# A change to a kernel

A Trainium2 kernel in raw Bass. Each change is traced through the code before it is run; then its result is given, and at the end why.

## The inputs

From the reference program:

~~~python
kernel_name = 'mk_lm_tower_d1_tok_ids768_r4_87e100'
~~~

The reference program's inputs, by name, type and shape:

~~~text
x: int32 [8, 1024]
mask_BS_i2_0: int32 [8, 1024]
L0_tok_token_table: float32 [8000, 192]
L0_tok_segm_table: float32 [3, 192]
L0_attn_qkv_weight: float32 [576, 192]
L0_attn_proj_weight: float32 [192, 192]
L0_ffn_w1: float32 [768, 192]
L0_ffn_b1: float32 [768]
L0_ffn_alpha_w1: float32 [768]
L0_ffn_alpha_a1: float32 [192]
L0_ffn_w2: float32 [192, 768]
L0_ffn_b2: float32 [192]
L0_ffn_alpha_w2: float32 [192]
L0_ffn_alpha_a2: float32 [768]
~~~

## The kernel

This version passes the check below.

~~~python
from contextlib import ExitStack
import concourse.bass as bass
from concourse import mybir
F32 = mybir.dt.float32
F16 = mybir.dt.float16
BF16 = mybir.dt.bfloat16
I32 = mybir.dt.int32
ALU = mybir.AluOpType
ACT = mybir.ActivationFunctionType
X = mybir.AxisListType.X
P = 128
B, SEQ = 8, 1024
C = 192
H, D = 12, 16
HID = 768
TB = SEQ // P
TH = TB // 2
NQ = TH * P
HALVES = 2 * B
KC = C // 2
HB = HID // P
KP = 2 * C // P
WB = 3 * C // KC
GH = 4
HG = H // GH
VE = D + 1
VW = H * VE + 2 * D - VE
GROUPS = 2 * H
UNITS = HG * TB
EPS = 1e-5
QN, QP = -8.0, 7.0
GELU_CLIP = 10.0
ROUND = 1.5 * 2.0 ** 23
MAGIC = float(0x5F3759DF)
QK_SCALE = 64.0
H_SCALE = 1024.0
W_TOP = 8192.0
SCORE_SCALE = D ** -0.5 / QK_SCALE ** 2
PLAN = """
; Y0
Y1 ; Y2 w0 z0
Y3 F0 ; F1
F2 ; F3 G0
G1 P0 ; G2
G3 H0 ; H1
H2 ; H3 l0
W0 W1 W2 ;
W3 W4 W5 ; R0 m0 N0
;
;
; I0 I1
I2 I3 A0 ; A1 A2
A3 ; B0 X0 X1 B1 X2 X3 r0 B2 X4 X5 r1 B3 C0 C1 C2 C3 r2 r3 S0 n0 n1
;
;
; x0
; D0
E0 n2 ; D1
x1 E1 n3 ;
; D2
E2 x2 ; D3
E3 x3 x4 x5 ;
"""
JOB_KINDS = "ABCDEFGHIWXY"
UNIT_WORK = [[[(w[0], int(w[1])) for w in half.split()] for half in line.split(";")]
             for line in PLAN.strip().split("\n")]
UNIT_WORK += [[[], []]] * (UNITS - len(UNIT_WORK))
JOBS = [w for unit in UNIT_WORK for part in unit for w in part if w[0] in JOB_KINDS]
X_UNIT = next(u for u, unit in enumerate(UNIT_WORK) if ("X", 0) in unit[0] + unit[1])
FIRST_PLAN = """
P0 R0 N0 A0 A1 A2 A3 v0 P0' R0' N0' B0 B1 r0 B2 r1 B3 r2 C0 C1 r3 C2 C3 S0
A0' A1' A2' A3' B0' B1' n0 n1 r0' r1' D0 E0 n2 B2' D1 E1 n3 B3' r2' C0' D2 E2 r3' D3 E3 S0'
n0' n1' C1' C2' C3' D0' E0' n2' D1' E1' n3' D2' E2' D3' E3'
"""
FIRST_WORK = [(w[0], int(w[1]), -1 if w[2:] else -2) for w in FIRST_PLAN.split()]
FIRST_GATHERED = range(3, 4)
GATHERED_BEFORE = {0: range(4, 8)}
GATHERED_AFTER = {0: range(8, 13), 1: range(13, HALVES)}
BANKS = 3
IN_TURN = [w for w in JOBS if w[0] not in "XB"]
LAG = {**dict.fromkeys("PNABCDE", 2), **dict.fromkeys("FGHIX", -1), "Y": -2, "W": 0}
PER_HALF = {**dict.fromkeys("ABCDEFGHIY", TH), **dict.fromkeys("XW", HB)}
def job_half(kind, s):
    return s + LAG[kind]
def job_runs(kind, s0):
    return s0 == 0 if kind == "W" else 0 <= job_half(kind, s0) < HALVES
def bank_of(job, s0):
    kind, t = job
    if s0 < 0:
        return jobs_of(s0).index((job, s0)) % BANKS
    return {"X": t % 2, "B": 2}[kind] if kind in "XB" else IN_TURN.index(job) % BANKS
def jobs_of(s0):
    if s0 < 0:
        return [((kind, t), s) for kind, t, s in FIRST_WORK if kind in JOB_KINDS]
    return [(job, s0) for job in JOBS if job_runs(job[0], s0)]
def job_before(job, s0):
    earlier = jobs_of(s0)
    earlier = earlier[:earlier.index((job, s0))]
    if s0 >= 0:
        earlier = jobs_of(s0 - 1) + earlier
    for other, s in reversed(earlier):
        if bank_of(other, s) == bank_of(job, s0):
            return other, s0 - s
    return None
def copied_by_act(kind, part, s0):
    return s0 < 0 and (kind in "ABCD" or (kind, part) == ("E", 1))
def layer(nc, x_tok, x_seg, tok_table, seg_table, w_qkv, w_proj, w1, b1, aw1, aa1, w2, b2, aw2, aa2,
          pos, out):
    ctx = ExitStack()
    with ctx:
        def sb(name, shape, dt=F32):
            return ctx.enter_context(nc.sbuf_tensor(name, shape, dt))
        def sem(name):
            return ctx.enter_context(nc.semaphore(name))
        h_all = sb("h_all", [P, B * TB * C])
        probs = sb("probs", [P, 2, GH, NQ])
        qT = sb("qT", [P, 2, H // 2, SEQ], F16)
        kA = sb("kA", [P, 2, H // 2, SEQ], F16)
        kB = sb("kB", [P, 2, H // 2, SEQ], F16)
        v_sb = sb("v_sb", [P, 2, TB, VW])
        o_nat = sb("o_nat", [P, TH, C])
        oT = sb("oT", [P, TH, 2, P])
        stack = sb("stack", [P, 2, 2, H, 4, D], F16)
        o_sb = sb("o_sb", [P, HG, NQ])
        gelu = sb("gelu", [P, HB, NQ])
        hq = sb("hq", [P, HB, NQ], BF16)
        sq = sb("sq", [P, 2, 2 * C])
        gelu_f = gelu[:].rearrange("p j n -> p (j n)")
        xf = gelu_f[:, 0:TH * C].rearrange("p (t c) -> p t c", c=C)
        y_sb = gelu_f[:, TH * C:2 * TH * C].rearrange("p (t c) -> p t c", c=C)
        hn = y_sb
        h_parts = o_nat[:].rearrange("p t c -> p (t c)").bitcast(F16).rearrange("p (t c) -> p t c", c=2 * C)
        hT = oT[:].rearrange("p t k n -> p (t k n)").bitcast(F16)[:, 0:TH * KP * P].rearrange(
            "p (t m n) -> p t m n", t=TH, m=KP)
        qk = [o_nat[:, 2 * t:2 * t + 2].rearrange("p t c -> p (t c)") for t in range(2)]
        hq_tail = hq[:, HB // 2:HB].rearrange("p j n -> p (j n)").bitcast(F32)
        qk += [hq_tail[:, t * 2 * C:(t + 1) * 2 * C] for t in range(2)]
        start_f = probs[:].rearrange("p a g n -> p (a g n)")
        def qk_at(half0, t):
            at = (half0 * TH + t) * 2 * C
            return start_f[:, at:at + 2 * C] if half0 < 2 else qk[t]
        def squares_at(half0, t):
            at = (2 * TH + t % 2) * 2 * C
            return start_f[:, at:at + 2 * C] if half0 < 2 else sq[:, t % 2]
        xq = sq[:, 1].bitcast(BF16).rearrange("p (t c) -> p t c", c=C)
        stack_f = stack[:].rearrange("p s n h a d -> p (s n h a d)")
        xqT = stack_f[0:KC, 0:2 * NQ].bitcast(BF16).rearrange("p (k n) -> p k n", k=2)
        gelu_f = gelu[:].rearrange("p j n -> p (j n)")
        xf = gelu_f[:, 0:TH * C].rearrange("p (t c) -> p t c", c=C)
        y_sb = gelu_f[:, TH * C:2 * TH * C].rearrange("p (t c) -> p t c", c=C)
        st, mv = sb("st", [P, 2, TH, 6]), sb("mv", [P, 2, TH, 2])
        vn, rn, wn = (sb(n, [P, 2, TH]) for n in ("vn", "rn", "wn"))
        vq, rq, wq_ = (sb(n, [P, TH, GROUPS]) for n in ("vq", "rq", "wq_"))
        ra2 = sb("ra2", [P, TH])
        rsum = sb("rsum", [P, H])
        gate_sb = sb("gate_sb", [P, 1])
        wh, wl = sb("wh", [P, KP, 3 * C], F16), sb("wl", [P, KP - 1, 3 * C], F16)
        wmean = sb("wmean", [P, KP, GROUPS])
        w_top, w_exp, w_scale, w_back = (sb(n, [P, 1]) for n in ("w_top", "w_exp", "w_scale", "w_back"))
        wpT = sb("wpT", [KC, 2, C])
        w1T = sb("w1T", [KC, 2, HID], BF16)
        w2T = sb("w2T", [P, HB, C], BF16)
        a1, ia1, a2, ia2 = (sb(n, [P, 1]) for n in ("a1", "ia1", "a2", "ia2"))
        bound, qlo, qhi = (sb(n, [P, 1]) for n in ("bound", "qlo", "qhi"))
        aw1_sb, iaw1, s1_sb, b1_sb = (sb(n, [P, HB]) for n in ("aw1_sb", "iaw1", "s1_sb", "b1_sb"))
        aw2c, iaw2 = sb("aw2c", [KC, 2]), sb("iaw2", [KC, 2])
        s2_row, b2_row = sb("s2_row", [P, C]), sb("b2_row", [P, C])
        ident = sb("ident", [P, P])
        ident_h = sb("ident_h", [P, P], F16)
        ident_b = sb("ident_b", [P, P], BF16)
        idx = sb("idx", [P, 2, B * TB], I32)
        wq_nat = start_f[0:KC, 0:2 * WB * C].rearrange("p (r c) -> p r c", c=2 * C)
        wp_nat = start_f[0:KC, 2 * WB * C:(2 * WB + 2) * C].rearrange("p (r c) -> p r c", c=C)
        aa1_in = start_f[:, (2 * WB + 2) * C:(2 * WB + 3) * C]
        aa2_in = start_f[:, (2 * WB + 3) * C:(2 * WB + 3) * C + HID]
        wT = qT[:].rearrange("p b i n -> p (b i n)").bitcast(F32)[:, 0:KP * 3 * C].rearrange("p (m c) -> p m c", m=KP)
        top_in = hq[0:KC].rearrange("p j n -> p (j n)").bitcast(F32)
        row_top, row_low, top_row = top_in[:, 0:WB], top_in[:, WB:2 * WB], top_in[:, 2 * WB:2 * WB + P]
        hq_f = hq[:].rearrange("p j n -> p (j n)").bitcast(F32)
        idx_in, idx_f = (hq_f[:, n * 2 * B * TB:(n + 1) * 2 * B * TB].rearrange("p (w b j) -> p w b j", w=2, b=B)
                         for n in (2, 3))
        idx_in = idx_in.bitcast(I32)
        qT_f = qT[:].rearrange("p b i n -> p (b i n)").bitcast(F32)[:, H // 4 * SEQ:H // 2 * SEQ]
        w1_nat = qT_f[:, 0:HB * C].rearrange("p (j c) -> p j c", c=C)
        w2_nat = qT_f[0:KC, HB * C:HB * C + 2 * HID].rearrange("p (r h) -> p r h", h=HID)
        ps_s = ctx.enter_context(nc.psum_tensor("ps_s", [P, GH, NQ], F32))
        ps_o = ctx.enter_context(nc.psum_tensor("ps_o", [P, NQ], F32))
        ps_j = ctx.enter_context(nc.psum_tensor("ps_j", [P, BANKS, 512], F32))
        idx_loaded, w_loaded, aw_loaded = sem("idx_loaded"), sem("w_loaded"), sem("aw_loaded")
        pos_loaded, ffn_loaded = sem("pos_loaded"), sem("ffn_loaded")
        seg_added, tok_added = ([sem(f"{n}{i}") for i in range(2)] for n in ("seg_added", "tok_added"))
        idx_ready, ident_ready = sem("idx_ready"), sem("ident_ready")
        zero_halves = [sem(f"zero_halves{b}") for b in range(2)]
        pool_step, dve_step = sem("pool_step"), sem("dve_step")
        weights_ready = sem("weights_ready")
        top_ready, top_mm = sem("top_ready"), sem("top_mm")
        ones_written, ffn_quantised = sem("ones_written"), sem("ffn_quantised")
        hn_ready, stack_ready, xq_ready, hq_ready = (
            sem(n) for n in ("hn_ready", "stack_ready", "xq_ready", "hq_ready"))
        scores_mm, exp_done, heads_mm, heads_out = (
            sem(n) for n in ("scores_mm", "exp_done", "heads_mm", "heads_out"))
        squared, summed, high_ready = sem("squared"), sem("summed"), sem("high_ready")
        out_ready, stored = sem("out_ready"), sem("stored")
        job_mm = {k: sem(f"{k}_mm") for k in PER_HALF}
        job_out = {k: sem(f"{k}_out") for k in PER_HALF}
        E_odd_out = sem("E_odd_out")
        def out_sems(kind):
            return [job_out["E"], E_odd_out] if kind == "E" else [job_out[kind]]
        def nth(half, t, per):
            return half * per + (t + 1)
        def h_tile(half, t):
            return h_all[:, bass.ds(half * (TH * C) + t * C, C)]
        def bank(job, s0):
            return ps_j[:, bank_of(job, s0), :]
        def bank16(job, s0, dt):
            return bank(job, s0).bitcast(dt)
        def attends(s0):
            return 0 <= s0 < HALVES
        def copies(s0, s, kind, t):
            if kind not in "ABCDEGI":
                return []
            half0 = job_half(kind, s0)
            tile, par = half0 % 2 * TH + t, half0 // 2 % 2
            ps, ps16 = bank((kind, t), s0), bank16((kind, t), s0, BF16 if kind == "I" else F16)
            three = lambda a: a[:, 0:KP * P].rearrange("p (m n) -> p m n", m=KP)
            two = lambda a: a[0:KC, 0:2 * P].rearrange("p (k n) -> p k n", k=2)
            six = lambda a: a[:, 0:H // 2 * P].rearrange("p (i n) -> p i n", n=P)
            here = slice(tile * P, (tile + 1) * P)
            if kind == "A":
                return [(hT[:, t], three(ps16))]
            if kind == "G":
                return [(oT[0:KC, t], two(ps))]
            if kind == "B":
                return [(qk_at(half0, t), ps[:, 0:2 * C])]
            if kind == "C":
                return [(v_sb[:, par, tile, 0:H * VE].rearrange("p (h e) -> p h e", e=VE)[:, :, 0:D],
                         ps[:, 0:C].rearrange("p (h d) -> p h d", d=D))]
            if kind == "D":
                return [(qT[:, par, :, here], six(ps16))]
            if kind == "E":
                return [(kA[0:P // 2, par, :, here], six(ps16[0:P // 2])),
                        (kB[P // 2:P, par, :, here], six(ps16[P // 2:P]))]
            if kind == "I":
                return [(xqT[:, :, t * P:(t + 1) * P], two(ps16))]
        def stack_parts(t):
            for n, (high, low) in enumerate(((slice(0, 2), slice(2, 4)), (slice(0, 4, 2), slice(1, 4, 2)))):
                src = sq[:, t % 2, n * C:(n + 1) * C].rearrange("p (h d) -> p h d", d=D)
                src = src.unsqueeze(2).broadcast_to([P, H, 2, D])
                yield stack[:, t % 2, n, :, high, :], stack[:, t % 2, n, :, low, :], src
        def halfsteps(eng, one):
            for s in range(2):
                one(s, s, s // 2)
            with eng.Fori(0, (B - 2) // 2) as turn:
                for k in range(4):
                    one(2 + k, turn * 4 + (2 + k), turn * 2 + (1 + k // 2))
            for s in range(HALVES - 2, HALVES + 2):
                one(s, s, s // 2)
        block = ctx.enter_context(nc.Block())
        @block.sync
        def _(sp):
            sp.dma_start(idx_in[:, 0], x_tok.rearrange("b (p j) -> p b j", j=TB)).then_inc(idx_loaded, 16)
            sp.dma_start(idx_in[:, 1], x_seg.rearrange("b (p j) -> p b j", j=TB)).then_inc(idx_loaded, 16)
            pos_v = pos.rearrange("(p j) c -> p (j c)", j=TB)
            def load_pos(b):
                sp.dma_start(h_all[:, b * TB * C:(b + 1) * TB * C], pos_v).then_inc(pos_loaded, 16)
                sp.wait_ge(pos_loaded, 16 * (b + 1))
            load_pos(0)
            for n in range(2):
                sp.dma_start(wq_nat[:, :, n * C:(n + 1) * C],
                             w_qkv.rearrange("(r p) c -> p r c", p=KC)).then_inc(w_loaded, 16)
            sp.dma_start(wp_nat, w_proj.rearrange("(r p) c -> p r c", p=KC)).then_inc(w_loaded, 16)
            sp.dma_start(w1_nat, w1.rearrange("(p j) c -> p j c", j=HB)).then_inc(ffn_loaded, 16)
            sp.dma_start(w2_nat, w2.rearrange("(p r) h -> p r h", r=2)).then_inc(ffn_loaded, 16)
            for b in range(1, B):
                load_pos(b)
            def one(s0, s, b):
                if not job_runs("Y", s0):
                    return
                y = job_half("Y", s)
                sp.wait_ge(out_ready, nth(y, 0, 1))
                sp.dma_start(out_rows[:, bass.ds(b - 1, 1), s0 % 2 * TH * C:(s0 % 2 + 1) * TH * C],
                             h_all[:, bass.ds(y * (TH * C), TH * C)]).then_inc(stored, 16)
            out_rows = out.rearrange("b (p j) c -> p b (j c)", j=TB)
            halfsteps(sp, one)
            sp.wait_ge(stored, 16 * HALVES)
        @block.gpsimd
        def _(pool):
            def gather(table, which, half, done):
                for j in range(TH):
                    t = half * TH + j
                    nc.gpsimd.indirect_dma_start(
                        out=h_all[:, t * C:(t + 1) * C], out_offset=None, in_=table,
                        in_offset=bass.IndirectOffsetOnAxis(ap=idx[:, which, t:t + 1], axis=0),
                        compute_op=ALU.add).then_inc(done, 16)
            for m in (ident, ident_h, ident_b):
                nc.gpsimd.memset(m[:], 0.0).then_inc(pool_step, 1)
            for n, m in enumerate((ident, ident_h, ident_b)):
                pool.wait_ge(pool_step, n + 1)
                nc.gpsimd.affine_select(out=m[:], in_=m[:], compare_op=ALU.not_equal, fill=1.0, base=0,
                                        pattern=[[-1, P]], channel_multiplier=1).then_inc(ident_ready, 1)
            def add_segments(half):
                pool.wait_ge(pos_loaded, 16 * (half // 2 + 1))
                gather(seg_table, 1, half, seg_added[half % 2])
            def add_tokens(half):
                pool.wait_ge(seg_added[half % 2], 16 * TH * (half // 2 + 1))
                if half >= 2:
                    pool.wait_ge(tok_added[half % 2], 16 * TH * (half // 2))
                gather(tok_table, 0, half, tok_added[half % 2])
            pool.wait_ge(idx_ready, 1)
            for half in range(2):
                add_segments(half)
            pool.wait_ge(idx_ready, 2)
            for half in range(2):
                add_tokens(half)
            add_segments(2)
            pool.wait_ge(ident_ready, 3)
            nc.gpsimd.memset(kA[P // 2:P, 0].bitcast(F32), 0.0).then_inc(zero_halves[0], 1)
            pool.wait_ge(zero_halves[0], 1)
            nc.gpsimd.memset(kB[0:P // 2, 0].bitcast(F32), 0.0).then_inc(zero_halves[0], 1)
            add_tokens(2)
            def gather_halves(halves):
                if halves:
                    add_segments(halves[0])
                for half in halves:
                    if half + 1 in halves:
                        add_segments(half + 1)
                    add_tokens(half)
            gather_halves(FIRST_GATHERED)
            def square(s0, s):
                if not job_runs("B", s0):
                    return
                half = job_half("B", s)
                for t in range(TH):
                    pool.wait_ge(job_out["B"], nth(half, t, TH))
                    if job_half("B", s0) or t >= 2:
                        pool.wait_ge(summed, half * TH + (t - 1))
                    nc.gpsimd.tensor_tensor(sq[:, t % 2], qk[t], qk[t], ALU.mult).then_inc(squared, 1)
            def split_low(s0, s):
                if not job_runs("D", s0):
                    return
                for t in range(TH):
                    pool.wait_ge(high_ready, nth(job_half("D", s), t, TH))
                    for high, low, src in stack_parts(t):
                        last = nc.gpsimd.tensor_tensor(low, src, high, ALU.subtract)
                    last.then_inc(stack_ready, 1)
            def add_result(s0, s):
                if not job_runs("Y", s0):
                    return
                y = job_half("Y", s)
                pool.wait_ge(job_out["Y"], nth(y, TH - 1, TH))
                nc.gpsimd.tensor_tensor(y_sb, y_sb, b2_row[:].unsqueeze(1).broadcast_to([P, TH, C]),
                                        ALU.add).then_inc(pool_step, 1)
                pool.wait_ge(pool_step, y + 4)
                hv = h_all[:, bass.ds(y * (TH * C), TH * C)]
                nc.gpsimd.tensor_tensor(hv, hv, gelu_f[:, TH * C:2 * TH * C],
                                        ALU.add).then_inc(out_ready, 1)
            def one(s0, s, b):
                gather_halves(GATHERED_BEFORE.get(s0, ()))
                add_result(s0, s)
                square(s0, s)
                split_low(s0, s)
                gather_halves(GATHERED_AFTER.get(s0, ()))
            for s in (-2, -1):
                split_low(s, s)
            halfsteps(pool, one)
        @block.scalar
        def _(act):
            act.dma_start(aa1_in, aa1.unsqueeze(0).broadcast_to([P, C])).then_inc(aw_loaded, 16)
            act.dma_start(aa2_in, aa2.unsqueeze(0).broadcast_to([P, HID])).then_inc(aw_loaded, 16)
            act.dma_start(aw1_sb[:], aw1.rearrange("(p j) -> p j", j=HB)).then_inc(aw_loaded, 16)
            act.dma_start(b1_sb[:], b1.rearrange("(p j) -> p j", j=HB)).then_inc(aw_loaded, 16)
            act.dma_start(aw2c[:], aw2.rearrange("(p r) -> p r", r=2)).then_inc(aw_loaded, 16)
            act.dma_start(s2_row[:], aw2.unsqueeze(0).broadcast_to([P, C])).then_inc(aw_loaded, 16)
            act.dma_start(b2_row[:], b2.unsqueeze(0).broadcast_to([P, C])).then_inc(aw_loaded, 16)
            act.wait_ge(weights_ready, 1)
            def copy_out(s0, s, kind, t):
                for part, (dst, src) in enumerate(copies(s0, s, kind, t)):
                    if not copied_by_act(kind, part, s0):
                        continue
                    half = job_half(kind, s)
                    if kind == "C" and t == 0:
                        act.wait_ge(ones_written, 1)
                    act.wait_ge(job_mm[kind], nth(half, t, TH))
                    scale = w_back[:] if kind in "BC" else 1.0
                    nc.scalar.activation(dst, src, ACT.Copy, scale=scale).then_inc(out_sems(kind)[part], 1)
            def square(s0, s, t):
                half = job_half("B", s)
                act.wait_ge(job_out["B"], nth(half, t, TH))
                if job_half("B", s0) or t >= 2:
                    act.wait_ge(summed, half * TH + (t - 1))
                nc.scalar.activation(squares_at(half, t), qk_at(half, t), ACT.Square).then_inc(squared, 1)
            def gelu_out(s0, s, j):
                half = job_half("X", s)
                act.wait_ge(job_mm["X"], nth(half, j, HB))
                if j == 0 and job_runs("Y", s0):
                    act.wait_ge(out_ready, nth(job_half("Y", s), 0, 1))
                nc.scalar.activation(gelu[:, j], bank(("X", j), s0), ACT.Gelu, bias=b1_sb[:, j:j + 1],
                                     scale=s1_sb[:, j:j + 1]).then_inc(job_out["X"], 1)
            def exps(s0, s, u, pair):
                act.wait_ge(scores_mm, 2 * UNITS * s + (2 * u + pair + 1))
                nc.scalar.activation(probs[:, u % 2, 2 * pair:2 * pair + 2], ps_s[:, 2 * pair:2 * pair + 2],
                                     ACT.Exp, scale=SCORE_SCALE).then_inc(exp_done, 1)
            def one(s0, s, b):
                for u in range(UNITS):
                    if u == X_UNIT and job_runs("X", s0):
                        for j in range(HB):
                            gelu_out(s0, s, j)
                    for pair in range(2):
                        if attends(s0):
                            exps(s0, s, u, pair)
            for kind, t, s in FIRST_WORK:
                copy_out(s, s, kind, t)
                if kind == "B":
                    square(s, s, t)
            halfsteps(act, one)
        @block.vector
        def _(dve):
            steps = {"done": 0, "turns": 0}
            def link(ins):
                steps["done"] += 1
                ins.then_inc(dve_step, 1)
                dve.wait_ge(dve_step, steps["turns"] + steps["done"])
            ts = nc.vector.tensor_scalar
            tt = nc.vector.tensor_tensor
            stt = nc.vector.scalar_tensor_tensor
            def rsqrt(y, v, w):
                link(ts(w.bitcast(I32), v.bitcast(I32), 1, None, ALU.logical_shift_right))
                link(ts(y.bitcast(I32), w.bitcast(I32), -1.0, MAGIC, ALU.mult, ALU.add))
                for _ in range(3):
                    link(stt(out=w, in0=y, scalar=-0.5, in1=y, op0=ALU.mult, op1=ALU.mult))
                    link(tt(w, w, v, ALU.mult))
                    link(stt(out=y, in0=w, scalar=1.5, in1=y, op0=ALU.add, op1=ALU.mult))
            def gate():
                nc.vector.memset(gate_sb[:], 0.0)
            def norm_stats(which, half):
                gate()
                for t in range(TH):
                    last = nc.vector.bn_stats(st[:, which, t], h_tile(half, t))
                link(last)
                gate()
                for t in range(TH):
                    last = nc.vector.bn_aggr(mv[:, which, t], st[:, which, t])
                link(last)
                scale = 1.0 if which else H_SCALE ** -2
                link(ts(vn[:, which], mv[:, which, :, 1], EPS, scale, ALU.add, ALU.mult))
            def norm_roots(s0):
                lo = 0 if job_runs("P", s0) else 1
                hi = 2 if job_runs("H", s0) else 1
                if lo < hi:
                    rsqrt(rn[:, lo:hi], vn[:, lo:hi], wn[:, lo:hi])
            def first_norm(s0, s):
                half = job_half("N", s)
                if job_runs("Y", s0):
                    dve.wait_ge(out_ready, nth(job_half("Y", s), 0, 1))
                if s0 == -1:
                    dve.wait_ge(job_mm["A"], TH)
                for t in range(TH):
                    last = ts(hn[:, t], h_tile(half, t), mv[:, 0, t, 0:1], rn[:, 0, t:t + 1],
                              ALU.subtract, ALU.mult)
                link(last)
                link(nc.vector.tensor_copy(h_parts[:, :, 0:C], hn))
                tt(h_parts[:, :, C:2 * C], hn, h_parts[:, :, 0:C], ALU.subtract).then_inc(hn_ready, 1)
            def quantise(dst, src, tmp, lo, hi):
                link(ts(tmp, src, lo, hi, ALU.max, ALU.min))
                return ts(dst, tmp, ROUND, -ROUND, ALU.add, ALU.add)
            def quantise_ffn():
                dve.wait_ge(ffn_loaded, 16 * 2)
                for nat, ia, n in ((w1_nat, iaw1, HB), (w2_nat, iaw2, 2)):
                    for j in range(n):
                        last = ts(nat[:, j], nat[:, j], ia[:, j:j + 1], None, ALU.mult)
                    link(last)
                    quantise(nat, nat, nat, QN, QP).then_inc(ffn_quantised, 1)
            def squares_sum(s0, s, t):
                half = job_half("B", s)
                dve.wait_ge(squared, nth(half, t, TH))
                nc.vector.tensor_reduce(vq[:, t], squares_at(job_half("B", s0), t).rearrange("p (g d) -> p g d", d=D),
                                        X, ALU.add).then_inc(summed, 1)
            def qk_roots(s0, s):
                dve.wait_ge(summed, nth(job_half("B", s), TH - 1, TH))
                link(ts(vq[:], vq[:], 1.0 / (D * QK_SCALE ** 2), EPS / QK_SCALE ** 2, ALU.mult, ALU.add))
                rsqrt(rq[:], vq[:], wq_[:])
            def split_qk(s0, s, t):
                half, h0 = job_half("D", s), job_half("D", s0)
                g = lambda a: a.rearrange("p (g d) -> p g d", d=D)
                if TH * h0 + t >= 2:
                    dve.wait_ge(stack_ready, half * TH + (t - 1))
                link(tt(g(sq[:, t % 2]), g(qk_at(h0, t)), rq[:, t, 0:GROUPS].unsqueeze(2).broadcast_to([P, GROUPS, D]), ALU.mult))
                if t == 0 and job_runs("X", s0):
                    dve.wait_ge(job_mm["X"], nth(job_half("X", s), HB - 1, HB))
                if TH * h0 + t >= 2:
                    dve.wait_ge(job_mm["E"], half * TH + (t - 1))
                for high, _, src in stack_parts(t):
                    last = nc.vector.tensor_copy(high, src)
                last.then_inc(high_ready, 1)
            def head_outputs(s0, s, group):
                dve.wait_ge(heads_mm, UNITS * s + TB * (group + 1))
                nc.vector.tensor_copy(o_sb[:, group], ps_o[:]).then_inc(heads_out, 1)
            def second_norm(s0, s):
                half = job_half("I", s)
                link(ts(ra2[:], rn[:, 1], ia1[:], None, ALU.mult))
                for t in range(TH):
                    last = ts(xf[:, t], h_tile(half, t), mv[:, 1, t, 0:1], ra2[:, t:t + 1],
                              ALU.subtract, ALU.mult)
                link(last)
                quantise(xq, xf, xf, QN, QP).then_inc(xq_ready, 1)
            def quantise_gelu(s0, s, t):
                dve.wait_ge(job_out["X"], nth(job_half("X", s), t, HB))
                link(ts(gelu[:, t], gelu[:, t], ia2[:], qlo[:], ALU.mult, ALU.max))
                link(ts(gelu[:, t], gelu[:, t], qhi[:], ROUND, ALU.min, ALU.add))
                ts(hq[:, t], gelu[:, t], ROUND, None, ALU.subtract).then_inc(hq_ready, 1)
            def job_result(s0, s, kind, t):
                if not job_runs(kind, s0):
                    return
                half, h0 = job_half(kind, s), job_half(kind, s0)
                job = (kind, t)
                ps = bank(job, s0)
                for part, (dst, src) in enumerate(copies(s0, s, kind, t)):
                    if copied_by_act(kind, part, s0):
                        continue
                    dve.wait_ge(job_mm[kind], nth(half, t, TH))
                    if kind in "BC":
                        last = ts(dst, src, w_back[:], None, ALU.mult)
                    else:
                        last = nc.vector.tensor_copy(dst, src)
                    last.then_inc(out_sems(kind)[part], 1)
                if kind == "W":
                    dve.wait_ge(job_mm["W"], t + 1)
                    if t < 3:
                        nc.vector.tensor_copy(
                            w1T[:, :, 2 * t * P:2 * (t + 1) * P],
                            ps[0:KC, :].rearrange("p (k n) -> p k n", k=2)).then_inc(job_out["W"], 1)
                    else:
                        nc.vector.tensor_copy(
                            w2T[:, 2 * (t - 3):2 * (t - 2)].rearrange("p j (c r) -> p j c r", r=2),
                            ps[:, 0:2 * C].rearrange("p (j r c) -> p j c r", j=2, r=2)).then_inc(job_out["W"], 1)
                if kind == "F":
                    dve.wait_ge(job_mm["F"], nth(half, t, TH))
                    heads = ps[:, 0:H * 2 * D].rearrange("p (h e) -> p h e", e=2 * D)
                    if h0 or t:
                        dve.wait_ge(job_out["F"], half * TH + t)
                    link(nc.vector.reciprocal(rsum[:], heads[:, :, D]))
                    tt(o_nat[:, t].rearrange("p (h d) -> p h d", d=D), heads[:, :, 0:D],
                       rsum[:].unsqueeze(2).broadcast_to([P, H, D]), ALU.mult).then_inc(job_out["F"], 1)
                if kind == "H":
                    dve.wait_ge(job_mm["H"], nth(half, t, TH))
                    tt(h_tile(half, t), ps[:, 0:C], h_tile(half, t), ALU.add).then_inc(job_out["H"], 1)
                    if t == TH - 1:
                        dve.wait_ge(job_out["H"], nth(half, t, TH))
                if kind == "Y":
                    dve.wait_ge(job_mm["Y"], nth(half, t, TH))
                    if h0 >= 1 and t == 0:
                        dve.wait_ge(out_ready, nth(half - 1, 0, 1))
                    tt(y_sb[:, t], ps[:, 0:C], s2_row[:], ALU.mult).then_inc(job_out["Y"], 1)
            def start():
                nc.vector.memset(v_sb[:], 1.0).then_inc(ones_written, 1)
                dve.wait_ge(idx_loaded, 32)
                for w, rows in ((1, seg_table.shape[0]), (0, tok_table.shape[0])):
                    link(ts(idx_f[:, w], idx_in[:, w], 0.0, float(rows), ALU.is_lt, ALU.mult))
                    link(tt(idx_f[:, w], idx_f[:, w], idx_in[:, w], ALU.add))
                    ts(idx[:, w], idx_f[:, w].rearrange("p b j -> p (b j)"), 0.0, float(rows - 1),
                       ALU.max, ALU.min).then_inc(idx_ready, 1)
                dve.wait_ge(aw_loaded, 16 * 7)
                for a, ia, src, n in ((a1, ia1, aa1_in, C), (a2, ia2, aa2_in, HID)):
                    link(nc.vector.tensor_reduce(a[:], src, X, ALU.add))
                    link(ts(a[:], a[:], 1.0 / n, None, ALU.mult))
                    link(nc.vector.reciprocal(ia[:], a[:]))
                link(ts(bound[:], ia2[:], -GELU_CLIP, None, ALU.mult))
                link(stt(out=bound[:], in0=ia2[:], scalar=GELU_CLIP, in1=bound[:], op0=ALU.mult, op1=ALU.max))
                link(ts(qhi[:], bound[:], QP, None, ALU.min))
                link(ts(qlo[:], bound[:], -1.0, QN, ALU.mult, ALU.max))
                link(ts(s1_sb[:], aw1_sb[:], a1[:], None, ALU.mult))
                link(ts(s2_row[:], s2_row[:], a2[:], None, ALU.mult))
                link(nc.vector.reciprocal(iaw1[:], aw1_sb[:]))
                link(nc.vector.reciprocal(iaw2[:], aw2c[:]))
                dve.wait_ge(w_loaded, 16 * 3)
                nc.vector.tensor_reduce(row_top, wq_nat[:, :, 0:C], X, ALU.max)
                link(nc.vector.tensor_reduce(row_low, wq_nat[:, :, 0:C], X, ALU.min))
                link(stt(out=row_top, in0=row_low, scalar=-1.0, in1=row_top, op0=ALU.mult, op1=ALU.max))
                link(nc.vector.tensor_reduce(w_top[0:KC], row_top, X, ALU.max))
                nc.vector.tensor_copy(top_row, w_top[0:KC].broadcast_to([KC, P])).then_inc(top_ready, 1)
                dve.wait_ge(top_mm, 1)
                link(nc.vector.tensor_reduce(w_top[:], ps_s[:, 3, 0:KC], X, ALU.max))
                link(ts(w_top[:], w_top[:], 2.0 ** -100, None, ALU.max))
                link(ts(w_exp[:].bitcast(I32), w_top[:].bitcast(I32), 23, None, ALU.logical_shift_right))
                link(ts(w_top[:].bitcast(I32), w_exp[:].bitcast(I32), 23, None, ALU.logical_shift_left))
                link(nc.vector.reciprocal(w_scale[:], w_top[:]))
                link(ts(w_scale[:], w_scale[:], W_TOP, None, ALU.mult))
                ts(w_back[:], w_top[:], 1.0 / (W_TOP * H_SCALE), None, ALU.mult)
                for m in range(KP):
                    nc.vector.tensor_copy(wT[:, m, 0:2 * C], ps_j[:, m, 0:2 * C])
                link(nc.vector.tensor_copy(wT[:, :, 2 * C:3 * C], ps_s[:, 0:KP, 0:C]))
                nc.vector.tensor_copy(wpT[:], ps_o[0:KC, 0:2 * C].rearrange("p (k c) -> p k c", k=2))
                g = wT[:, :, 0:2 * C].rearrange("p m (g d) -> p m g d", d=D)
                link(nc.vector.tensor_reduce(wmean[:], g, X, ALU.add))
                link(ts(wmean[:], wmean[:], -1.0 / D, None, ALU.mult))
                for m in range(KP):
                    g = wT[:, m, 0:2 * C].rearrange("p (g d) -> p g d", d=D)
                    last = tt(g, g, wmean[:, m].unsqueeze(2).broadcast_to([P, GROUPS, D]), ALU.add)
                link(last)
                link(ts(wT, wT, w_scale[:], None, ALU.mult))
            def split_weights():
                link(nc.vector.tensor_copy(wh[:], wT))
                tt(wl[:], wT[:, 0:KP - 1], wh[:, 0:KP - 1], ALU.subtract).then_inc(weights_ready, 1)
            def work(s0, s, kind, t):
                if kind == "P" and job_runs("P", s0):
                    p = job_half("P", s)
                    dve.wait_ge(tok_added[s0 % 2], (p - s0 % 2 + 2) * (TH * 8))
                    norm_stats(0, p)
                elif kind == "l" and job_runs("H", s0):
                    norm_stats(1, job_half("H", s))
                elif kind == "R":
                    norm_roots(s0)
                elif kind == "N" and job_runs("N", s0):
                    first_norm(s0, s)
                elif kind == "m" and job_runs("I", s0):
                    second_norm(s0, s)
                elif kind == "r" and job_runs("B", s0):
                    squares_sum(s0, s, t)
                elif kind == "S" and job_runs("B", s0):
                    qk_roots(s0, s)
                elif kind == "n" and job_runs("D", s0):
                    split_qk(s0, s, t)
                elif kind == "x" and job_runs("X", s0):
                    quantise_gelu(s0, s, t)
                elif kind == "v":
                    split_weights()
                elif kind == "z" and s0 == 0:
                    nc.vector.memset(kA[P // 2:P, 1].bitcast(F32), 0.0).then_inc(zero_halves[1], 1)
                    nc.vector.memset(kB[0:P // 2, 1].bitcast(F32), 0.0).then_inc(zero_halves[1], 1)
                elif kind == "w" and s0 == 0:
                    quantise_ffn()
                elif kind in job_out:
                    job_result(s0, s, kind, t)
            def one(s0, s):
                for u in range(UNITS):
                    for n, unit_part in enumerate(UNIT_WORK[u]):
                        if n == 1 and u % TB == 0:
                            if u == 0 and attends(s0 - 1):
                                head_outputs(s0 - 1, s - 1, HG - 1)
                            elif u and attends(s0):
                                head_outputs(s0, s, u // TB - 1)
                        for kind, t in unit_part:
                            work(s0, s, kind, t)
            start()
            for kind, t, s in FIRST_WORK:
                work(s, s, kind, t)
            for s in range(2):
                one(s, s)
            before = steps["done"]
            with dve.Fori(0, (B - 2) // 2) as turn:
                steps["turns"] = turn * LINKS_PER_TURN
                for k in range(4):
                    one(2 + k, turn * 4 + (2 + k))
            assert steps["done"] - before == LINKS_PER_TURN, steps["done"] - before
            steps["turns"] = ((B - 2) // 2 - 1) * LINKS_PER_TURN
            for s in range(HALVES - 2, HALVES + 2):
                one(s, s)
        @block.tensor
        def _(pe):
            mm = nc.tensor.matmul
            def start():
                pe.wait_ge(ident_ready, 3)
                pe.wait_ge(w_loaded, 16 * 3)
                for m in range(KP):
                    for r in range(WB):
                        dst = ps_j[:, m, r * KC:(r + 1) * KC] if r < 4 else ps_s[:, m, (r - 4) * KC:(r - 3) * KC]
                        nc.tensor.transpose(dst, wq_nat[:, r, m * P:(m + 1) * P], ident[0:KC, 0:KC])
                for k in range(2):
                    for r in range(2):
                        nc.tensor.transpose(ps_o[0:KC, k * C + r * KC:k * C + (r + 1) * KC],
                                            wp_nat[:, r, k * KC:(k + 1) * KC], ident[0:KC, 0:KC])
                pe.wait_ge(top_ready, 1)
                nc.tensor.transpose(ps_s[:, 3, 0:KC], top_row, ident[0:KC, 0:KC]).then_inc(top_mm, 1)
            def scores(s0, s, u):
                par, nh = s0 // 2 % 2, s0 % 2
                group, m = divmod(u, TB)
                if u == 0 and nh == 0:
                    if s0 <= 2:
                        pe.wait_ge(zero_halves[par], 2)
                    pe.wait_ge(job_out["D"], (s + 2) * TH)
                    pe.wait_ge(job_out["E"], (s + 2) * TH)
                    pe.wait_ge(E_odd_out, (s + 2) * TH)
                for j in range(GH):
                    if j % 2 == 0 and (u or attends(s0 - 1)):
                        pe.wait_ge(exp_done, 2 * UNITS * s + (2 * u - 1 + j // 2))
                    head = GH * group + j
                    k = kA if head % 2 == 0 else kB
                    last = mm(ps_s[:, j], k[:, par, head // 2, m * P:(m + 1) * P],
                              qT[:, par, head // 2, nh * NQ:(nh + 1) * NQ], start=True, stop=True)
                    if j % 2:
                        last.then_inc(scores_mm, 1)
            def heads(s0, s, u):
                par = s0 // 2 % 2
                group, m = divmod(u, TB)
                if u == 0 and s0 % 2 == 0:
                    pe.wait_ge(job_out["C"], (s + 2) * TH)
                if m == 0 and (group or attends(s0 - 1)):
                    pe.wait_ge(heads_out, HG * s + group)
                pe.wait_ge(exp_done, 2 * UNITS * s + (2 * u + 2))
                for j in range(GH):
                    last = mm(ps_o[32 * j:32 * j + 2 * D, :], v_sb[:, par, m, (GH * group + j) * VE:(GH * group + j) * VE + 2 * D],
                              probs[:, u % 2, j], start=(m == 0), stop=(m == TB - 1))
                last.then_inc(heads_mm, 1)
            def job(s0, s, kind, t):
                if not job_runs(kind, s0):
                    return
                half, h0 = job_half(kind, s), job_half(kind, s0)
                prior = job_before((kind, t), s0)
                if prior:
                    (pk, pt), back = prior
                    for out_sem in out_sems(pk):
                        pe.wait_ge(out_sem, nth(job_half(pk, s - back), pt, PER_HALF[pk]))
                ps = bank((kind, t), s0)
                if kind == "A":
                    if t == 0:
                        pe.wait_ge(hn_ready, nth(half, 0, 1))
                    for m in range(KP):
                        last = nc.tensor.transpose(bank16((kind, t), s0, F16)[:, m * P:(m + 1) * P],
                                                   h_parts[:, t, m * P:(m + 1) * P], ident_h[:])
                if kind == "B":
                    if (s0, t) == (-2, 0):
                        pe.wait_ge(weights_ready, 1)
                    pe.wait_ge(job_out["A"], nth(half, t, TH))
                if kind in "BC":
                    lo, hi = (0, 2 * C) if kind == "B" else (2 * C, 3 * C)
                    passes = [(m, wh[:, m, lo:hi]) for m in range(KP)] + [(m, wl[:, m, lo:hi]) for m in range(KP - 1)]
                    for n, (m, w) in enumerate(passes):
                        last = mm(ps[:, 0:hi - lo], hT[:, t, m], w, start=(n == 0), stop=(n == len(passes) - 1))
                if kind in "DE":
                    pe.wait_ge(stack_ready, nth(half, t, TH))
                    for i in range(H // 2):
                        src = stack[:, t % 2, "DE".index(kind), 2 * i:2 * i + 2].rearrange("p h a d -> p (h a d)")
                        last = nc.tensor.transpose(bank16((kind, t), s0, F16)[:, i * P:(i + 1) * P], src, ident_h[:])
                if kind == "F":
                    if t == 0:
                        pe.wait_ge(heads_out, nth(half, HG - 1, HG))
                    for g in range(HG):
                        last = nc.tensor.transpose(ps[:, g * P:(g + 1) * P], o_sb[:, g, t * P:(t + 1) * P], ident[:])
                if kind == "G":
                    pe.wait_ge(job_out["F"], nth(half, t, TH))
                    for k in range(2):
                        last = nc.tensor.transpose(ps[0:KC, k * P:(k + 1) * P], o_nat[:, t, k * KC:(k + 1) * KC], ident[:])
                if kind == "H":
                    pe.wait_ge(job_out["G"], nth(half, t, TH))
                    for k in range(2):
                        last = mm(ps[:, 0:C], oT[0:KC, t, k], wpT[:, k], start=(k == 0), stop=(k == 1))
                if kind == "I":
                    if t == 0:
                        pe.wait_ge(xq_ready, nth(half, 0, 1))
                    for k in range(2):
                        last = nc.tensor.transpose(bank16((kind, t), s0, BF16)[0:KC, k * P:(k + 1) * P],
                                                   xq[:, t, k * KC:(k + 1) * KC], ident_b[:])
                if kind == "X":
                    if t == 0:
                        pe.wait_ge(job_out["I"], nth(half, TH - 1, TH))
                    for k in range(2):
                        last = mm(ps, w1T[:, k, t * P:(t + 1) * P], xqT[:, k], start=(k == 0), stop=(k == 1))
                if kind == "W":
                    pe.wait_ge(ffn_quantised, 1 + t // 3)
                    for n in range(4):
                        if t < 3:
                            k, j = n // 2, 2 * t + n % 2
                            last = nc.tensor.transpose(ps[0:KC, n * P:(n + 1) * P], w1_nat[:, j, k * KC:(k + 1) * KC], ident[:])
                        else:
                            j, r = 2 * (t - 3) + n // 2, n % 2
                            last = nc.tensor.transpose(ps[:, n * KC:(n + 1) * KC], w2_nat[:, r, j::HB], ident[0:KC, 0:KC])
                if kind == "Y":
                    if t == 0:
                        pe.wait_ge(hq_ready, nth(half, HB - 1, HB))
                    for j in range(HB):
                        last = mm(ps[:, 0:C], hq[:, j, t * P:(t + 1) * P], w2T[:, j], start=(j == 0), stop=(j == HB - 1))
                last.then_inc(job_mm[kind], 1)
            def one(s0, s, b):
                for u in range(UNITS):
                    first, second = UNIT_WORK[u]
                    if attends(s0):
                        scores(s0, s, u)
                    for kind, t in first:
                        if kind in job_mm:
                            job(s0, s, kind, t)
                    if u and attends(s0):
                        heads(s0, s, u - 1)
                    elif not u and attends(s0 - 1):
                        heads(s0 - 1, s - 1, UNITS - 1)
                    for kind, t in second:
                        if kind in job_mm:
                            job(s0, s, kind, t)
            start()
            for kind, t, s in FIRST_WORK:
                if kind in JOB_KINDS:
                    job(s, s, kind, t)
            halfsteps(pe, one)
LINKS_PER_TURN = 4 * 54
_INS = ['x', 'mask_BS_i2_0', 'L0_tok_token_table', 'L0_tok_segm_table', 'L0_attn_qkv_weight',
        'L0_attn_proj_weight', 'L0_ffn_w1', 'L0_ffn_b1', 'L0_ffn_alpha_w1', 'L0_ffn_alpha_a1',
        'L0_ffn_w2', 'L0_ffn_b2', 'L0_ffn_alpha_w2', 'L0_ffn_alpha_a2']
def positions():
    import numpy as np
    at = np.arange(SEQ, dtype=np.float32)[:, None]
    ids = np.arange(C, dtype=np.float32)[None, :]
    even_exp = np.floor(ids / np.float32(2.0)) * np.float32(2.0) / np.float32(C)
    angle = at / np.power(np.float32(10000.0), even_exp)
    return np.where(np.arange(C) % 2 == 0, np.sin(angle), np.cos(angle)).astype(np.float32)
def kernel(**inputs):
    import numpy as np
    import concourse.bacc as bacc
    from concourse.bass_utils import run_bass_kernel_spmd
    nc = bacc.Bacc("TRN2", target_bir_lowering=False, num_devices=1)
    arrays, args = {}, []
    for name, a in [(n, inputs[n]) for n in _INS] + [("positions", positions())]:
        a = np.ascontiguousarray(a)
        arrays[f"in_{name}"] = a
        args.append(nc.dram_tensor(f"in_{name}", a.shape, mybir.dt.from_np(a.dtype), kind="ExternalInput").ap())
    out = nc.dram_tensor("out", (B, SEQ, C), F32, kind="ExternalOutput").ap()
    layer(nc, *args, out)
    r = run_bass_kernel_spmd(nc, [arrays], core_ids=[0])
    return r.results[0]["out"]
~~~

## The check

Each version is built for the chip and then run in the instruction-level simulator with its race detector on. The run must end, and the outputs must be finite and agree with the reference within bounds. A version can fail by a data race, a semaphore race, a deadlock, NaN or inf, wrong values, a read of memory that it has not written, or a refusal by the build. The simulator fills memory that was never written with NaN and refuses most reads of bytes that still belong to an earlier tile.

## Change 1, to the kernel above

~~~diff
--- before.py
+++ after.py
@@ -103,7 +103,7 @@
             return other, s0 - s
     return None
 def copied_by_act(kind, part, s0):
-    return s0 < 0 and (kind in "ABCD" or (kind, part) == ("E", 1))
+    return (kind, part) == ("E", 1) or s0 < 0 and kind in "ABCD"
 def layer(nc, x_tok, x_seg, tok_table, seg_table, w_qkv, w_proj, w1, b1, aw1, aa1, w2, b2, aw2, aa2,
           pos, out):
     ctx = ExitStack()
@@ -408,6 +408,9 @@
                     for pair in range(2):
                         if attends(s0):
                             exps(s0, s, u, pair)
+                        for kind, t in UNIT_WORK[u][pair]:
+                            if kind == "E" and job_runs("E", s0):
+                                copy_out(s0, s, kind, t)
             for kind, t, s in FIRST_WORK:
                 copy_out(s, s, kind, t)
                 if kind == "B":
~~~

### Trace

1. Hunk 1 makes `copied_by_act` true for ("E", 1) at every s0; for s0 < 0 the set stays "ABCD" plus ("E", 1). Both `copy_out` and `job_result` use it. It touches `kB[64:128]`, the E bank in `ps_j` and `E_odd_out`. Hunk 2 adds, after each `exps` slot in ACT's `one`, `copy_out(s0, s, "E", t)` for the E entries of `UNIT_WORK[u][pair]`.

2. Is each copy made exactly once? In `job_result` DVE skips part 1 through `continue` and keeps part 0 into `kA[0:64]` with E_out. In `copy_out` ACT skips part 0 and increments `out_sems("E")[1]`, which is `E_odd_out`. The plan puts E0 at u=18, E1 at 19, E2 at 21 and E3 at 22, all in the first half, so pair 0. Each half therefore gives four increments. `job_runs("E", s0)` holds for s0 up to 13. The loop covers real s = 2..13 (three turns of four), and s = 14..17 are skipped. With the eight from the first work, the total is 64 = 16 halves × 4.

3. Are the values right inside the `Fori`? `copies` uses s0 for tile and parity. s0 = 2..5 and s = turn*4 + s0 agree modulo 4. The wait uses `nth(half, t, TH)` with half = s+2: at s=0, E0 waits for E_mm 9; at s=7, E2 waits for 39; at s=13, E3 waits for 64. `gelu_out` already forms such symbolic waits on ACT. The names kind and t inside `one` are local.

4. Can ACT block PE for ever at u=18? ACT runs exps(18, 0), then waits for E0. PE issues scores(18), which needs only exp_done of unit 17, and then E0 ahead of heads(17). E0's bank is index 35 % 3 = 2. Its prior job is C2 (32), copied by DVE at u=13. It also needs stack_ready from n0, which precedes it on DVE and Pool. scores(19) needs exps(18, 1), which ACT issues after the copy; PE has issued E0 by then. No cycle closes here.

5. Later units: E1 (37, bank 1) follows D0; E2 (39, bank 0) follows D1; E3 (41, bank 2) follows D2. Those D copies are on DVE. D2 (38, bank 2) at u=20 waits for E0's outputs, given by ACT at u=18. D3 (40, bank 1) at u=21 waits for E1's, given at u=19. n2 and n3 wait for the E0 and E1 matmul counts, not for ACT. DVE's x1..x5 need gelus that ACT finished at u=13. At the s+1 boundary ACT finished E3 before exps(22, 1), so PE's next scores are reachable.

6. Could PE overwrite a bank that ACT still reads? `for out_sem in out_sems(pk)` waits for both E semaphores at the prior job's nth value: Y2 (bank 2) waits for E3, and Y0 (bank 0) for E2. When Y is absent, `job_before` still picks the latest job in that bank. Covered.

7. ACT and DVE may read one E bank together. DVE reads partitions 0–63 and ACT 64–127, which are different quadrants; the Trainium skill's PSUM page says different quadrants of one bank may be accessed at the same time.

8. Is `kB` rewritten while scores read it? At s=2, half 4 goes to parity 0, last read by scores of s=0 and 1. Those precede the E transpose on PE, and matmuls complete in program order, so ACT's E_mm wait covers the WAR. For the RAW, scores at s=2 wait for E_odd_out ≥ 16, which is halves 0..3 complete. The zero memsets touch `kB[0:64]`, disjoint from ACT's rows.

9. Did DVE order carry anything else? No later DVE instruction reads `kB[64:128]`. The removed copy was not a `link`, so `LINKS_PER_TURN` stays 216. E_odd_out now has ACT alone as its incrementer, in order, which leaves no mixed producers.

10. Operands: ACT reads fp16 PSUM [64, 6, 128] at partition 64 and writes fp16 SBUF, with Copy at scale 1.0. PSUM reads may have any dtype on ScalarE, and the first work issues the same form. Copy is in every table set, so Exp and Gelu are undisturbed.

11. Riskiest is ACT's blocking wait at u=18 between exp pairs. It closes because PE issues E0 right after scores(18), before heads(17) and scores(19). Bank reuse closes by `for out_sem in out_sems(pk)`. No fault remains, so a pass is forecast.

Verdict before the run: it passes the check (chance of passing: 94 in 100).

### Result

The version passed the check.

## Why change 1 passed

A near version failed with a semaphore race:

~~~text
SemaphoreRace: PE (I-6156) waits for semaphore $148 D_out >= 10, which can be met by DVE (I-2885) (incremented it to 10) and also by Activation (I-1116) (incremented it to 11): on hardware the wait may pass after either.
~~~

From that version to this one:

~~~diff
--- before.py
+++ after.py
@@ -103,8 +103,6 @@
             return other, s0 - s
     return None
-def copied_by_act(kind, part, s0, t):
-    if s0 < 0:
-        return kind in "ABCD" or (kind, part) == ("E", 1)
-    return kind == "D" and t >= 2
+def copied_by_act(kind, part, s0):
+    return (kind, part) == ("E", 1) or s0 < 0 and kind in "ABCD"
 def layer(nc, x_tok, x_seg, tok_table, seg_table, w_qkv, w_proj, w1, b1, aw1, aa1, w2, b2, aw2, aa2,
           pos, out):
@@ -378,5 +376,5 @@
             def copy_out(s0, s, kind, t):
                 for part, (dst, src) in enumerate(copies(s0, s, kind, t)):
-                    if not copied_by_act(kind, part, s0, t):
+                    if not copied_by_act(kind, part, s0):
                         continue
                     half = job_half(kind, s)
@@ -412,5 +410,5 @@
                             exps(s0, s, u, pair)
                         for kind, t in UNIT_WORK[u][pair]:
-                            if kind == "D" and job_runs("D", s0):
+                            if kind == "E" and job_runs("E", s0):
                                 copy_out(s0, s, kind, t)
             for kind, t, s in FIRST_WORK:
@@ -521,5 +519,5 @@
                 ps = bank(job, s0)
                 for part, (dst, src) in enumerate(copies(s0, s, kind, t)):
-                    if copied_by_act(kind, part, s0, t):
+                    if copied_by_act(kind, part, s0):
                         continue
                     dve.wait_ge(job_mm[kind], nth(half, t, TH))
~~~

The easiest place to break is a completion count shared by two engines. The printed version moves a whole series. ACT makes every `("E", 1)` copy and alone increments `E_odd_out`. DVE keeps part 0 and `job_out["E"]`, because `out_sems` gives E two semaphores. A value such as `nth(half, t, TH)` on `E_odd_out` therefore has one in-order source.

The near version split one series: `return kind == "D" and t >= 2`. D0 and D1 of half 2 bring `D_out` to 9 and 10 from DVE, and ACT's D2 brings it to 11. The wait for 10 is likely E2's, whose bank was last used by D1. D2's transpose is already issued by then, and nothing orders ACT's D2 copy after DVE's D1 copy, so ACT's increment could supply the tenth. The message states this rule: the wait may pass after either engine.

D still changes engine after the first work. That change is ordered: PE waits for `D_out` at `(s + 2) * TH`, which is 8 at s=0, before it issues half 2's D jobs.

ACT's new waits also close: PE issues E0 after `scores` of unit 18 and before anything that needs ACT's later exps. A chip run of either version is not run.

The trace in hindsight. The forecast was right. Step 9 decided it: `E_odd_out` has ACT alone as incrementer, with no mixed producers, which is what the near version lacked for `D_out`. Steps 4 and 5 support it with the issue order, and step 6 with the waits on both E semaphores before bank reuse. Recounted: E0 at index 35 is in bank 2 after C2; the E_mm waits are 9, 39 and 64; the total is 8 + 14 × 4 = 64; the links are 216. No step rested on left-out lines. The result settles in the simulator the doubts about ACT blocking and about two engines reading one E bank; on the chip the latter rests on the quadrant statement.

To carry over. When copies move to another engine, check for each completion semaphore whether two engines now increment it with nothing ordering them around a waited value; moving a whole series that has its own semaphore avoids this, splitting one series by tile does not.
